# A change to a kernel

A Trainium2 kernel in raw Bass. Each change is traced through the code before it is run; then its result is given, and at the end why.

## The inputs

The reference program's inputs, by name, type and shape:

~~~text
r_dense_features: float32 [2048, 128]
ids: int32 [2048, 26]
tbl_0: float32 [1250, 128]
tbl_1: float32 [1000, 128]
tbl_2: float32 [1000, 128]
tbl_3: float32 [1000, 128]
tbl_4: float32 [125000, 128]
tbl_5: float32 [12500, 128]
tbl_6: float32 [1000, 128]
tbl_7: float32 [1000, 128]
tbl_8: float32 [1000, 128]
tbl_9: float32 [1000, 128]
tbl_10: float32 [12500, 128]
tbl_11: float32 [12500, 128]
tbl_12: float32 [12500, 128]
tbl_13: float32 [12500, 128]
tbl_14: float32 [1000, 128]
tbl_15: float32 [12500, 128]
tbl_16: float32 [1250, 128]
tbl_17: float32 [1250, 128]
tbl_18: float32 [1000, 128]
tbl_19: float32 [1250, 128]
tbl_20: float32 [12500, 128]
tbl_21: float32 [1250, 128]
tbl_22: float32 [12500, 128]
tbl_23: float32 [1250, 128]
tbl_24: float32 [1250, 128]
tbl_25: float32 [1000, 128]
W_top1: float32 [607, 512]
b_top1: float32 [512]
W_top2: float32 [512, 256]
b_top2: float32 [256]
W_top3: float32 [256, 1]
~~~

## The kernel

This version passes the check below.

~~~python
from contextlib import ExitStack
import numpy as np
import concourse.bass as bass
from concourse import mybir
F32 = mybir.dt.float32
F32R = mybir.dt.float32r
I32 = mybir.dt.int32
ALU = mybir.AluOpType
ACT = mybir.ActivationFunctionType
P = 128
D = 128
GROUP = 2 * P
ONEHOT = 6
QUAD = 4
BLOCK = 32
BANK = 512
def feature_order(rows):
    small = sorted(sorted(range(len(rows)), key=lambda f: (rows[f], f))[:ONEHOT])
    return [f for f in range(len(rows)) if f not in small], small
def pair_chunks(slots):
    return -(-(slots - 1) // QUAD)
def build_tower(nc, dense, ids, onehot_ids, tables, w1, b1, w2, b2, w3, y_out):
    SAMPLES = dense.shape[0]
    GROUPS = SAMPLES // GROUP
    NF = len(tables)
    SLOTS = NF + 1
    gathered_f, onehot_f = feature_order([t.shape[0] for t in tables])
    NX = 1 + len(gathered_f)
    PER = BANK // P
    NT = -(-NX // PER)
    BATCHES = [list(range(-(-NX * q // NT), -(-NX * (q + 1) // NT))) for q in range(NT)]
    NB = 2 * NT
    TABLE_ROWS = tables[onehot_f[0]].shape[0]
    assert all(tables[f].shape[0] == TABLE_ROWS for f in onehot_f)
    RC = 8
    RP = TABLE_ROWS // RC
    assert RP * RC == TABLE_ROWS and RP <= P
    HALVES = 2 * len(onehot_f)
    RING = 3
    NO = -(-len(onehot_f) // 2)
    PC = pair_chunks(SLOTS)
    KC = PC + 1
    H1, H2 = w1.shape[2], w2.shape[1]
    M1, M2 = H1 // P, H2 // P
    NG = SLOTS - 1
    NF_ROWS = SLOTS - 1
    RUNS = P // QUAD
    LHS = BLOCK * (QUAD - 1) + NF_ROWS
    PARTS = 4
    ACC_READY = M1 // 2 + 2
    IP = RUNS // PARTS
    assert M1 == 4 and HALVES % RING == 0 and IP * QUAD * NG <= 2 * BANK and BLOCK * QUAD == P
    STEPS = [("old", 0), ("old", 1), ("turn", 0), ("old", 2), ("turn", 1), ("old", 3),
             ("turn", 2), ("onehot", 0), ("turn", 3), ("onehot", 1),
             ("turn", 4), ("layer1", 0), ("layer1", 1), ("turn", 5), ("onehot", 2),
             ("turn", 6), ("layer1", 2), ("turn", 7), ("layer1", 3),
             ("turn", 8), ("new", 0), ("new", 1), ("turn", 9), ("new", 2), ("layer2", 0),
             ("turn", 10), ("new", 3), ("turn", 11), ("layer3", 0)]
    STEPS_FIRST = [("piece", 0), ("piece", 1), ("piece", 2), ("onehot", 0), ("turn", 0), ("piece", 3),
                   ("turn", 1), ("piece", 4), ("onehot", 1), ("piece", 5), ("turn", 2), ("onehot", 2),
                   ("piece", 6), ("turn", 3), ("piece", 7), ("turn", 4), ("piece", 8),
                   ("turn", 5), ("piece", 9), ("turn", 6), ("new", 0), ("new", 1),
                   ("piece", 10), ("turn", 7), ("new", 2), ("turn", 8), ("new", 3), ("turn", 9),
                   ("turn", 10), ("turn", 11)]
    STEPS_LAST = [("old", 0), ("old", 1), ("old", 2), ("old", 3), ("layer1", 0), ("layer1", 1),
                  ("layer1", 2), ("layer1", 3), ("layer2", 0), ("layer3", 0)]
    assert NB == 12 and NO == 3 and NT == 6
    def uses(steps):
        return [(kind, i // 2 if kind == "layer1" else i) for kind, i in steps
                if kind in ("onehot", "layer2", "layer3") or (kind == "layer1" and i % 2)]
    USES_FIRST, USES, USES_LAST = uses(STEPS_FIRST), uses(STEPS), uses(STEPS_LAST)
    assert len(USES_FIRST) % 2 == len(USES) % 2
    def acc_use(g, kind, i):
        which = (kind, i // 2 if kind == "layer1" else i)
        if isinstance(g, int) and g == 0:
            return USES_FIRST.index(which)
        order = USES_LAST if isinstance(g, int) and g == GROUPS else USES
        return g * len(USES) + (order.index(which) - len(USES) + len(USES_FIRST))
    def acc_place(g, kind, i):
        order = USES
        if isinstance(g, int) and g in (0, GROUPS):
            order = USES_FIRST if g == 0 else USES_LAST
        return order.index((kind, i // 2 if kind == "layer1" else i))
    def acc_bank(g, kind, i):
        return acc_place(g, kind, i) % 2
    def acc_distance(g, kind, i):
        place = acc_place(g, kind, i)
        return 2 if place >= 2 or len(USES) % 2 == 0 else 1 + 2 * place
    with ExitStack() as ctx:
        def sb(name, shape, dt=F32):
            return ctx.enter_context(nc.sbuf_tensor(name, shape, dt))
        def psum(name, shape):
            return ctx.enter_context(nc.psum_tensor(name, shape, F32))
        def sem(name):
            return ctx.enter_context(nc.semaphore(name))
        idx = sb("idx", [P, 2, NF], I32)
        rows = sb("rows", [P, 2, NX, D])
        feats = sb("feats", [P, 2, RUNS, QUAD, BLOCK])
        onehot_idx = sb("onehot_idx", [P, len(onehot_f), GROUP], I32)
        first_row = sb("first_row", [P, 1])
        first_row_i = sb("first_row_i", [P, 1], I32)
        onehot = sb("onehot", [P, RING, RC // 2, GROUP], F32R)
        table_high = sb("table_high", [P, len(onehot_f), RC, D], F32R)
        table_low = sb("table_low", [P, len(onehot_f), RC, D], F32R)
        w1_high = sb("w1_high", [P, KC, H1], F32R)
        w1_low = sb("w1_low", [P, KC, H1], F32R)
        w2_high = sb("w2_high", [P, M1, H2], F32R)
        w2_low = sb("w2_low", [P, M1, H2], F32R)
        w3_sb = sb("w3_sb", [P, M2])
        b1_sb = sb("b1_sb", [P, M1])
        b2_sb = sb("b2_sb", [P, M2])
        pairs = sb("pairs", [P, PC, GROUP])
        z_high = sb("z_high", [P, KC, GROUP], F32R)
        z_low = sb("z_low", [P, KC, GROUP], F32R)
        h1 = sb("h1", [P, M1, GROUP])
        h1_high = sb("h1_high", [P, M1, GROUP], F32R)
        h1_low = sb("h1_low", [P, M1, GROUP], F32R)
        h2 = sb("h2", [P, M2, GROUP])
        y_sb = sb("y_sb", [1, GROUP])
        ident = sb("ident", [P, P])
        STAGE = [rows[:, 1, NX - 2 * RC:NX - RC, :].rearrange("p x d -> p (x d)"),
                 rows[:, 1, NX - RC:NX, :].rearrange("p x d -> p (x d)"),
                 h1[:, :, :].rearrange("p m n -> p (m n)"),
                 pairs[:, 0:PC // 2 + 1, :].rearrange("p c n -> p (c n)")]
        IN_ROWS = 2
        TURNS = len(STAGE) - IN_ROWS
        second = h2[:, :, :].rearrange("p m n -> p (m n)")
        turned = psum("turned", [P, 2, BANK])
        gram = psum("gram", [P, 2, 2, BANK])
        acc = psum("acc", [P, 2, BANK])
        idx_in = [sem(f"idx_in{t}") for t in range(2)]
        dense_in = [sem(f"dense_in{t}") for t in range(2)]
        gathered = [[sem(f"gathered{t}_{q}") for q in range(NT)] for t in range(2)]
        onehot_idx_in = sem("onehot_idx_in")
        small_in = sem("small_in")
        second_in = sem("second_in")
        second_added = sem("second_added")
        piece_high_ready = sem("piece_high_ready")
        piece_ready = sem("piece_ready")
        ident_zero = sem("ident_zero")
        ident_ready = sem("ident_ready")
        numbers_made = sem("numbers_made")
        numbers_ready = sem("numbers_ready")
        cleared = sem("cleared")
        turned_ready = sem("turned_ready")
        turned_out = sem("turned_out")
        onehot_ready = sem("onehot_ready")
        onehot_used = sem("onehot_used")
        acc_ready = sem("acc_ready")
        acc_out = sem("acc_out")
        gram_ready = sem("gram_ready")
        gram_out_even = sem("gram_out_even")
        gram_out_odd = sem("gram_out_odd")
        idx_relative = sem("idx_relative")
        dense_high_ready = sem("dense_high_ready")
        dense_ready = sem("dense_ready")
        z_high_ready = sem("z_high_ready")
        z_ready = sem("z_ready")
        h1_even_out = sem("h1_even_out")
        h1_ready = sem("h1_ready")
        y_stored = sem("y_stored")
        pool_passed = sem("pool_passed")
        sp_passed = sem("sp_passed")
        act_passed = sem("act_passed")
        pieces = []
        for n, f in enumerate(onehot_f):
            pieces.append((tables[f].rearrange("(p c) d -> p c d", c=RC),
                           table_high[0:RP, n, :, :], table_low[0:RP, n, :, :]))
        for c in range(0, KC, 2):
            e = min(c + 2, KC)
            pieces.append((w1[c:e].rearrange("c p n -> p c n"), w1_high[:, c:e, :], w1_low[:, c:e, :]))
        DENSE_PIECE = len(pieces) - 1
        pieces.append((w2.rearrange("(c p) n -> p c n", p=P), w2_high[:, :, :], w2_low[:, :, :]))
        def staged(n):
            p, a, b = pieces[n][1].shape
            k = n if n < len(STAGE) else IN_ROWS + (n - IN_ROWS) % TURNS
            return STAGE[k][0:p, 0:a * b].rearrange("p (a b) -> p a b", b=b)
        piece_in = [sem(f"piece_in{n}") for n in range(len(pieces))]
        def slot_columns(t, first, count):
            whole = feats[:, t, :, :, :].rearrange("p i s x -> p x s i")
            return whole[:, first:first + count, :, :]
        def by_run(v):
            return v.rearrange("p x (s i) -> p x s i", i=RUNS)
        def gram_block(k, s, j):
            n = len(range(j, NG, QUAD))
            v = gram[BLOCK * s:BLOCK * s + NF_ROWS, k, :, 0:(IP // 2) * QUAD * NG]
            v = v.rearrange("p a (i x) -> p a i x", x=QUAD * NG)
            return v[:, :, :, s * NG + j:s * NG + j + QUAD * (n - 1) + 1:QUAD], n
        def pair_block(t, part, s, j, n):
            first = t * P + s * RUNS + part * IP
            v = pairs[BLOCK * j:BLOCK * j + NF_ROWS, 0:n, first:first + IP]
            return v.rearrange("p c (a i) -> p a i c", a=2)
        block = ctx.enter_context(nc.Block())
        @block.sync
        def _(sp):
            def load_piece(n):
                if n >= len(STAGE):
                    sp.wait_ge(piece_ready, n - TURNS + 1)
                sp.dma_start(staged(n), pieces[n][0]).then_inc(piece_in[n], 16)
            def load_tile(g, t):
                at = g * GROUP + t * P
                if not (isinstance(g, int) and g == 0):
                    at = sp.snap(at)
                    for q in range(NT):
                        n = len([x for x in BATCHES[q] if x])
                        sp.wait_ge(gathered[t][q], g * (16 * n))
                        sp.sem_inc(sp_passed, 1)
                sp.dma_start(idx[:, t, :], ids[bass.ds(at, P), :]).then_inc(idx_in[t], 16)
                if not (isinstance(g, int) and g == 0):
                    sp.wait_ge(turned_ready, g * NB + (t * NT + 1 - NB))
                    sp.sem_inc(sp_passed, 1)
                sp.dma_start(rows[:, t, 0, :], dense[bass.ds(at, P), :]).then_inc(dense_in[t], 16)
            def load_onehot_idx(g):
                at = g * GROUP
                if not (isinstance(g, int) and g == 0):
                    at = sp.snap(at)
                    sp.wait_ge(onehot_ready, g * HALVES)
                    sp.sem_inc(sp_passed, 1)
                src = onehot_ids[:, bass.ds(at, GROUP)].rearrange("(o k) b -> o k b", o=1)
                sp.dma_start(onehot_idx[:, :, :], src.to_broadcast([P, len(onehot_f), GROUP]))\
                  .then_inc(onehot_idx_in, 16)
            load_tile(0, 0)
            load_onehot_idx(0)
            for n in range(2):
                load_piece(n)
            load_tile(0, 1)
            for n in range(2, len(onehot_f)):
                load_piece(n)
            for n in range(len(onehot_f), len(pieces)):
                load_piece(n)
            sp.dma_start(second, w1[KC]).then_inc(second_in, 16)
            sp.dma_start(b1_sb[:, :], b1).then_inc(small_in, 16)
            sp.dma_start(b2_sb[:, :], b2).then_inc(small_in, 16)
            sp.dma_start(w3_sb[:, :], w3).then_inc(small_in, 16)
            with sp.Fori(1, GROUPS) as g:
                load_tile(g, 0)
                load_onehot_idx(g)
                load_tile(g, 1)
        @block.gpsimd
        def _(pool):
            pool.memset(ident[:, :], 0.0).then_inc(ident_zero, 1)
            pool.iota(first_row_i[:, :], pattern=[[0, 1]], base=0, channel_multiplier=RC)\
                .then_inc(numbers_made, 1)
            pool.wait_ge(ident_zero, 1)
            pool.affine_select(out=ident[:, :], in_=ident[:, :], compare_op=ALU.not_equal, fill=1.0,
                               base=0, pattern=[[-1, P]], channel_multiplier=1).then_inc(ident_ready, 1)
            def gather_group(g, first):
                for t in range(2):
                    pool.wait_ge(idx_in[t], g * 16 + 16)
                    if first and t == 1:
                        pool.wait_ge(piece_ready, IN_ROWS)
                    for q in range(NT):
                        if not first:
                            pool.wait_ge(turned_ready, g * NB + (t * NT + q + 1 - NB))
                            pool.sem_inc(pool_passed, 1)
                        for x in BATCHES[q]:
                            if x == 0:
                                continue
                            f = gathered_f[x - 1]
                            pool.indirect_dma_start(
                                out=rows[:, t, x, :], out_offset=None, in_=tables[f],
                                in_offset=bass.IndirectOffsetOnAxis(ap=idx[:, t, f:f + 1], axis=0),
                            ).then_inc(gathered[t][q], 16)
            gather_group(0, True)
            with pool.Fori(1, GROUPS) as g:
                gather_group(g, False)
        @block.tensor
        def _(pe):
            def transposes(g, b, first):
                t, q = divmod(b, NT)
                n = len([x for x in BATCHES[q] if x])
                if q == 0:
                    pe.wait_ge(dense_in[t], g * 16 + 16)
                pe.wait_ge(gathered[t][q], g * (16 * n) + 16 * n)
                if not (first and b < 2):
                    pe.wait_ge(turned_out, g * NB + (b - 1))
                for k, x in enumerate(BATCHES[q]):
                    last = pe.transpose(turned[:, b % 2, k * P:(k + 1) * P], rows[:, t, x, :], ident[:, :])
                last.then_inc(turned_ready, 1)
            def acc_free(g, kind, i, first):
                use = acc_use(g, kind, i)
                if not (first and use < 2):
                    pe.wait_ge(acc_out, use - acc_distance(g, kind, i) + 1)
            def onehot_bank(g, i, first):
                acc_free(g, "onehot", i, first)
                for n in range(2 * i, min(2 * i + 2, len(onehot_f))):
                    out = acc[:, acc_bank(g, "onehot", i), (n % 2) * GROUP:(n % 2 + 1) * GROUP]
                    if first:
                        pe.wait_ge(piece_ready, n + 1)
                    for h in range(2):
                        pe.wait_ge(onehot_ready, g * HALVES + (2 * n + h + 1))
                        for c in range(RC // 2):
                            for part, table in enumerate((table_high, table_low)):
                                last = pe.matmul(out, lhsT=table[0:RP, n, h * (RC // 2) + c, :],
                                                 rhs=onehot[0:RP, (2 * n + h) % RING, c, :],
                                                 start=(h == 0 and c == 0 and part == 0),
                                                 stop=(h == 1 and c == RC // 2 - 1 and part == 1))
                        last.then_inc(onehot_used, 1)
            def gram_part(g, t, part, first):
                tile_parts = g * (2 * PARTS) + (t * PARTS + part)
                if part == 0:
                    pe.wait_ge(turned_out, g * NB + (t + 1) * NT)
                    if t == 0:
                        pe.wait_ge(acc_out, acc_use(g, "onehot", NO - 1) + 1)
                k = part % 2
                if not (first and t == 0 and part < 2):
                    done = g * PARTS + (t * (PARTS // 2) + part // 2)
                    pe.wait_ge(gram_out_odd if k else gram_out_even, done)
                for i in range(IP):
                    a, b = divmod(i, IP // 2)
                    last = pe.matmul(gram[0:LHS, k, a, b * QUAD * NG:(b + 1) * QUAD * NG],
                                     lhsT=feats[:, t, part * IP + i, :, :].rearrange("p s x -> p (s x)")[:, 0:LHS],
                                     rhs=feats[:, t, part * IP + i, :, 1:SLOTS], start=True, stop=True)
                last.then_inc(gram_ready, 1)
            def passes(out, lhs, rhs, chunks, m):
                (lh, ll), (rh, rl) = lhs, rhs
                todo = [(a, b, c) for c in range(chunks) for a, b in ((lh, rh), (lh, rl), (ll, rh))]
                for n, (a, b, c) in enumerate(todo):
                    last = pe.matmul(out, lhsT=a[:, c, m * P:(m + 1) * P], rhs=b[:, c, :],
                                     start=(n == 0), stop=(n == len(todo) - 1))
                return last
            def layer1(g, m):
                if m == 0:
                    pe.wait_ge(z_ready, g * 2)
                if m % 2 == 0:
                    acc_free(g, "layer1", m, False)
                out = acc[:, acc_bank(g, "layer1", m), (m % 2) * GROUP:(m % 2 + 1) * GROUP]
                last = passes(out, (w1_high, w1_low), (z_high, z_low), KC, m)
                if m % 2:
                    last.then_inc(acc_ready, 1)
            def layer2(g):
                pe.wait_ge(h1_ready, g * M1)
                acc_free(g, "layer2", 0, False)
                for m in range(M2):
                    out = acc[:, acc_bank(g, "layer2", 0), m * GROUP:(m + 1) * GROUP]
                    last = passes(out, (w2_high, w2_low), (h1_high, h1_low), M1, m)
                last.then_inc(acc_ready, 1)
            def layer3(g):
                pe.wait_ge(acc_out, acc_use(g, "layer2", 0) + 1)
                for c in range(M2):
                    last = pe.matmul(acc[0:1, acc_bank(g, "layer3", 0), 0:GROUP], lhsT=w3_sb[:, c:c + 1],
                                     rhs=h2[:, c, :], start=(c == 0), stop=(c == M2 - 1))
                last.then_inc(acc_ready, 1)
            def step(g, what, first=False):
                kind, i = what
                if kind == "turn":
                    transposes(g, i, first)
                elif kind == "old":
                    gram_part(g - 1, 1, i, False)
                elif kind == "new":
                    gram_part(g, 0, i, first)
                elif kind == "onehot":
                    onehot_bank(g, i, first)
                elif kind == "layer1":
                    layer1(g, i)
                elif kind == "layer2":
                    layer2(g)
                elif kind == "layer3":
                    layer3(g)
            pe.wait_ge(ident_ready, 1)
            pe.wait_ge(cleared, 1)
            for what in STEPS_FIRST:
                step(0, what, True)
            pe.wait_ge(piece_ready, len(pieces))
            pe.wait_ge(small_in, 48)
            with pe.Fori(1, GROUPS) as g:
                for what in STEPS:
                    step(g, what)
            for what in STEPS_LAST:
                step(GROUPS, what)
        @block.scalar
        def _(act):
            def piece_high(n):
                high = pieces[n][1]
                act.wait_ge(piece_in[n], 16)
                if n == DENSE_PIECE:
                    act.wait_ge(second_added, 1)
                act.copy(high, staged(n)).then_inc(piece_high_ready, 1)
            def turned_move(g, b, first):
                t, q = divmod(b, NT)
                act.wait_ge(turned_ready, g * NB + (b + 1))
                if not first:
                    if q == 0:
                        act.wait_ge(gram_ready, g * (2 * PARTS) + (t - 1) * PARTS)
                        act.wait_ge(dense_ready, g * 2 + (t - 1))
                xs = BATCHES[q]
                act.copy(slot_columns(t, xs[0], len(xs)),
                         by_run(turned[:, b % 2, 0:len(xs) * P].rearrange("p (x b) -> p x b", b=P)))\
                   .then_inc(turned_out, 1)
            def onehot_move(g, i, first):
                ns = range(2 * i, min(2 * i + 2, len(onehot_f)))
                act.wait_ge(onehot_used, g * HALVES + (2 * ns[-1] + 2))
                if not first and i == 0:
                    act.wait_ge(gram_ready, g * (2 * PARTS))
                src = acc[:, acc_bank(g, "onehot", i), 0:len(ns) * GROUP].rearrange("p (n b) -> p n b", n=len(ns))
                for t in range(2):
                    last = act.copy(slot_columns(t, NX + ns[0], len(ns)), by_run(src[:, :, t * P:(t + 1) * P]))
                last.then_inc(acc_out, 1)
            def gram_move(g, t, part, first):
                act.wait_ge(gram_ready, g * (2 * PARTS) + (t * PARTS + part + 1))
                if first and part == 0:
                    act.wait_ge(cleared, 2)
                for s in range(QUAD):
                    for j in range(QUAD):
                        src, n = gram_block(0, s, j)
                        last = act.copy(pair_block(t, part, s, j, n), src)
                last.then_inc(gram_out_even, 1)
            def relu1(g, half):
                act.wait_ge(acc_ready, g * ACC_READY + (half + 1 - ACC_READY))
                for m in (2 * half, 2 * half + 1):
                    src = acc[:, acc_bank(g, "layer1", m), (m % 2) * GROUP:(m % 2 + 1) * GROUP]
                    act.activation(h1[:, m, :], src, ACT.Relu, bias=b1_sb[:, m:m + 1])
                    last = act.activation(h1_high[:, m, :], src, ACT.Relu, bias=b1_sb[:, m:m + 1])
                    if m % 2 == 0:
                        last.then_inc(h1_even_out, 1)
                last.then_inc(acc_out, 1)
            def relu2(g):
                act.wait_ge(acc_ready, g * ACC_READY - 1)
                for m in range(M2):
                    last = act.activation(h2[:, m, :], acc[:, acc_bank(g, "layer2", 0), m * GROUP:(m + 1) * GROUP],
                                          ACT.Relu, bias=b2_sb[:, m:m + 1])
                last.then_inc(acc_out, 1)
            def y_move(g, first):
                act.wait_ge(acc_ready, g * ACC_READY)
                if not first:
                    act.wait_ge(y_stored, g * 16 - 16)
                act.copy(y_sb[:, :], acc[0:1, acc_bank(g, "layer3", 0), 0:GROUP]).then_inc(acc_out, 1)
                at = (g - 1) * GROUP if isinstance(g, int) else act.snap((g - 1) * GROUP)
                act.wait_ge(acc_out, acc_use(g, "layer3", 0) + 1)
                act.sem_inc(act_passed, 1)
                act.dma_start(y_out[bass.ds(at, GROUP), :].rearrange("b o -> o b"), y_sb[:, :])\
                   .then_inc(y_stored, 16)
            def step(g, what, first=False):
                kind, i = what
                if kind == "turn":
                    turned_move(g, i, first)
                elif kind == "piece":
                    piece_high(i)
                elif kind == "old" and i % 2 == 0:
                    gram_move(g - 1, 1, i, g_is(g, 1))
                elif kind == "new" and i % 2 == 0:
                    gram_move(g, 0, i, first)
                elif kind == "onehot":
                    onehot_move(g, i, first)
                elif kind == "layer1" and i % 2:
                    relu1(g, i // 2)
                elif kind == "layer2":
                    relu2(g)
                elif kind == "layer3":
                    y_move(g, g_is(g, 1))
            def g_is(g, n):
                return isinstance(g, int) and g == n
            for what in STEPS_FIRST:
                step(0, what, True)
            act.wait_ge(small_in, 48)
            for what in STEPS:
                step(1, what)
            with act.Fori(2, GROUPS) as g:
                for what in STEPS:
                    step(g, what)
            for what in STEPS_LAST:
                step(GROUPS, what)
            act.wait_ge(y_stored, 16 * GROUPS)
        @block.vector
        def _(dve):
            dve.memset(feats[:, :, :, :, SLOTS:BLOCK], 0.0).then_inc(cleared, 1)
            dve.wait_ge(numbers_made, 1)
            dve.tensor_copy(first_row[:, :], first_row_i[:, :]).then_inc(numbers_ready, 1)
            dve.wait_ge(numbers_ready, 1)
            def piece_low(n):
                _, high, low = pieces[n]
                if n == DENSE_PIECE:
                    dve.wait_ge(piece_in[n], 16)
                    dve.wait_ge(second_in, 16)
                    last = staged(n)[:, high.shape[1] - 1, :]
                    dve.tensor_add(last, last, second).then_inc(second_added, 1)
                dve.wait_ge(piece_high_ready, n + 1)
                dve.tensor_sub(low, staged(n), high).then_inc(piece_ready, 1)
            def half_table(g, n, first):
                if n == 0:
                    dve.wait_ge(onehot_idx_in, g * 16 + 16)
                    dve.tensor_scalar(onehot_idx[:, :, :], onehot_idx[:, :, :], first_row[:, 0:1], None,
                                      ALU.subtract).then_inc(idx_relative, 1)
                    dve.wait_ge(idx_relative, g + 1)
                if not (first and n < RING):
                    dve.wait_ge(onehot_used, g * HALVES + (n - RING + 1))
                for c in range(RC // 2):
                    k = (n % 2) * (RC // 2) + c
                    last = dve.tensor_scalar(onehot[:, n % RING, c, :], onehot_idx[:, n // 2, :],
                                             float(k), None, ALU.is_equal)
                last.then_inc(onehot_ready, 1)
            def gram_move(g, t, part):
                dve.wait_ge(gram_ready, g * (2 * PARTS) + (t * PARTS + part + 1))
                for s in range(QUAD):
                    for j in range(QUAD):
                        src, n = gram_block(1, s, j)
                        last = dve.tensor_copy(pair_block(t, part, s, j, n), src)
                last.then_inc(gram_out_odd, 1)
            def layer1_done(g):
                return g * ACC_READY - 2
            def split_dense(g, t, first):
                dve.wait_ge(turned_out, g * NB + (t * NT + 1))
                if not first:
                    dve.wait_ge(acc_ready, layer1_done(g))
                mine = slice(t * P, (t + 1) * P)
                high, low = by_run(z_high[:, PC:KC, mine]), by_run(z_low[:, PC:KC, mine])
                dve.tensor_copy(high, slot_columns(t, 0, 1)).then_inc(dense_high_ready, 1)
                dve.wait_ge(dense_high_ready, g * 2 + (t + 1))
                dve.tensor_sub(low, slot_columns(t, 0, 1), high).then_inc(dense_ready, 1)
            def split_pairs(g, t):
                dve.wait_ge(gram_out_even, g * PARTS + (t + 1) * (PARTS // 2))
                dve.wait_ge(gram_out_odd, g * PARTS + (t + 1) * (PARTS // 2))
                mine = slice(t * P, (t + 1) * P)
                dve.tensor_copy(z_high[:, 0:PC, mine], pairs[:, :, mine]).then_inc(z_high_ready, 1)
                dve.wait_ge(z_high_ready, g * 2 + (t + 1))
                dve.tensor_sub(z_low[:, 0:PC, mine], pairs[:, :, mine], z_high[:, 0:PC, mine])\
                   .then_inc(z_ready, 1)
            def h1_split(g, m):
                if m % 2:
                    dve.wait_ge(acc_out, acc_use(g, "layer1", m) + 1)
                else:
                    dve.wait_ge(h1_even_out, g * (M1 // 2) + (m // 2 + 1 - M1 // 2))
                dve.tensor_sub(h1_low[:, m, :], h1[:, m, :], h1_high[:, m, :]).then_inc(h1_ready, 1)
            def step(g, what, first=False):
                kind, i = what
                if kind == "half":
                    half_table(g, i, first)
                elif kind == "next_half":
                    half_table(g + 1, i, False)
                elif kind == "piece":
                    piece_low(i)
                elif kind == "clear_pairs":
                    dve.wait_ge(piece_ready, len(pieces) - 1)
                    dve.memset(pairs[:, :, :], 0.0).then_inc(cleared, 1)
                    dve.wait_ge(cleared, 2)
                elif kind == "old":
                    gram_move(g - 1, 1, i)
                elif kind == "new":
                    gram_move(g, 0, i)
                elif kind == "split_old":
                    split_pairs(g - 1, 1)
                elif kind == "split_new":
                    split_pairs(g, 0)
                elif kind == "dense":
                    split_dense(g, i, first)
                elif kind == "h1":
                    h1_split(g, i)
            OWN_FIRST = [("piece", 0), ("half", 0), ("half", 1), ("piece", 1), ("half", 2), ("piece", 2),
                         ("half", 3), ("half", 4), ("piece", 3), ("half", 5), ("half", 6), ("piece", 4),
                         ("half", 7), ("half", 8), ("piece", 5), ("half", 9), ("half", 10), ("half", 11),
                         ("piece", 6), ("piece", 7), ("piece", 8), ("piece", 9),
                         ("clear_pairs", 0), ("piece", 10), ("new", 1), ("new", 3), ("dense", 0), ("dense", 1),
                         ("next_half", 0), ("next_half", 1), ("next_half", 2), ("split_new", 0)]
            OWN = [("old", 1), ("old", 3), ("half", 3), ("half", 4), ("half", 5), ("split_old", 0),
                   ("half", 6), ("half", 7), ("half", 8), ("half", 9), ("half", 10), ("h1", 0), ("h1", 1),
                   ("half", 11), ("h1", 2), ("h1", 3), ("dense", 0), ("new", 1), ("dense", 1),
                   ("next_half", 0), ("next_half", 1), ("next_half", 2), ("new", 3), ("split_new", 0)]
            OWN_END = [what for what in OWN if what[0] != "next_half"]
            OWN_LAST = [("old", 1), ("old", 3), ("split_old", 0), ("h1", 0), ("h1", 1), ("h1", 2), ("h1", 3)]
            for what in OWN_FIRST:
                step(0, what, True)
            with dve.Fori(1, GROUPS - 1) as g:
                for what in OWN:
                    step(g, what)
            for what in OWN_END:
                step(GROUPS - 1, what)
            for what in OWN_LAST:
                step(GROUPS, what)
def kernel(**inputs):
    import concourse.bacc as bacc
    from concourse.bass_utils import run_bass_kernel_spmd
    tables = [np.ascontiguousarray(inputs[f"tbl_{f}"]) for f in range(26)]
    gathered_f, onehot_f = feature_order([t.shape[0] for t in tables])
    slots = len(tables) + 1
    feature = [0] + [f + 1 for f in gathered_f + onehot_f]
    w1 = np.asarray(inputs["W_top1"])
    number = np.full((slots, slots), -1)
    number[np.triu_indices(slots, 1)] = np.arange(slots * (slots - 1) // 2)
    chunks = pair_chunks(slots)
    laid = np.zeros((chunks + 2, P, w1.shape[1]), w1.dtype)
    for g in range(1, slots):
        c, j = divmod(g - 1, QUAD)
        for f in range(g):
            a, b = sorted((feature[f], feature[g]))
            laid[c, BLOCK * j + f] = w1[D + number[a, b]]
    laid[chunks] = w1[0:D]
    laid[chunks + 1] = w1[w1.shape[0] - D:]
    ids = np.ascontiguousarray(inputs["ids"])
    arrays = {
        "dense": np.ascontiguousarray(inputs["r_dense_features"]),
        "ids": ids,
        "onehot_ids": np.ascontiguousarray(ids.T[onehot_f]),
        "w1": laid,
        "b1": np.ascontiguousarray(np.asarray(inputs["b_top1"]).reshape(-1, P).T),
        "w2": np.ascontiguousarray(inputs["W_top2"]),
        "b2": np.ascontiguousarray(np.asarray(inputs["b_top2"]).reshape(-1, P).T),
        "w3": np.ascontiguousarray(np.asarray(inputs["W_top3"]).reshape(-1, P).T),
    }
    for f, t in enumerate(tables):
        arrays[f"tbl_{f}"] = t
    nc = bacc.Bacc("TRN2", target_bir_lowering=False, num_devices=1)
    aps = {n: nc.dram_tensor(n, a.shape, mybir.dt.from_np(a.dtype), kind="ExternalInput").ap()
           for n, a in arrays.items()}
    y = nc.dram_tensor("y", (ids.shape[0], 1), F32, kind="ExternalOutput").ap()
    build_tower(nc, aps["dense"], aps["ids"], aps["onehot_ids"], [aps[f"tbl_{f}"] for f in range(26)],
                aps["w1"], aps["b1"], aps["w2"], aps["b2"], aps["w3"], y)
    result = run_bass_kernel_spmd(nc, [arrays], core_ids=[0])
    return result.results[0]["y"]
~~~

## The check

Each version is built for the chip and then run in the instruction-level simulator with its race detector on. The run must end, and the outputs must be finite and agree with the reference within bounds. A version can fail by a data race, a semaphore race, a deadlock, NaN or inf, wrong values, a read of memory that it has not written, or a refusal by the build. The simulator fills memory that was never written with NaN and refuses most reads of bytes that still belong to an earlier tile.

## Change 1, to the kernel above

~~~diff
--- before.py
+++ after.py
@@ -50,20 +50,19 @@
     ACC_READY = M1 // 2 + 2
     IP = RUNS // PARTS
     assert M1 == 4 and HALVES % RING == 0 and IP * QUAD * NG <= 2 * BANK and BLOCK * QUAD == P
-    STEPS = [("old", 0), ("old", 1), ("turn", 0), ("old", 2), ("turn", 1), ("old", 3),
-             ("turn", 2), ("onehot", 0), ("turn", 3), ("onehot", 1),
-             ("turn", 4), ("layer1", 0), ("layer1", 1), ("turn", 5), ("onehot", 2),
-             ("turn", 6), ("layer1", 2), ("turn", 7), ("layer1", 3),
-             ("turn", 8), ("new", 0), ("new", 1), ("turn", 9), ("new", 2), ("layer2", 0),
-             ("turn", 10), ("new", 3), ("turn", 11), ("layer3", 0)]
+    STEPS = [("old", 0), ("old", 1), ("turn", 0), ("old", 2), ("old", 3), ("turn", 1), ("split_old", 0),
+             ("onehot", 0), ("turn", 2), ("onehot", 1), ("turn", 3), ("layer1", 0),
+             ("turn", 4), ("layer1", 1), ("turn", 5), ("onehot", 2), ("turn", 6), ("layer1", 2),
+             ("turn", 7), ("layer1", 3), ("turn", 8), ("new", 0), ("turn", 9), ("new", 1), ("new", 2),
+             ("turn", 10), ("layer2", 0), ("new", 3), ("turn", 11), ("layer3", 0), ("split_new", 0)]
     STEPS_FIRST = [("piece", 0), ("piece", 1), ("piece", 2), ("onehot", 0), ("turn", 0), ("piece", 3),
-                   ("turn", 1), ("piece", 4), ("onehot", 1), ("piece", 5), ("turn", 2), ("onehot", 2),
-                   ("piece", 6), ("turn", 3), ("piece", 7), ("turn", 4), ("piece", 8),
-                   ("turn", 5), ("piece", 9), ("turn", 6), ("new", 0), ("new", 1),
-                   ("piece", 10), ("turn", 7), ("new", 2), ("turn", 8), ("new", 3), ("turn", 9),
-                   ("turn", 10), ("turn", 11)]
-    STEPS_LAST = [("old", 0), ("old", 1), ("old", 2), ("old", 3), ("layer1", 0), ("layer1", 1),
-                  ("layer1", 2), ("layer1", 3), ("layer2", 0), ("layer3", 0)]
+                   ("turn", 1), ("piece", 4), ("piece", 5), ("onehot", 1), ("piece", 6), ("turn", 2),
+                   ("piece", 7), ("onehot", 2), ("turn", 3), ("piece", 8), ("turn", 4), ("piece", 9),
+                   ("turn", 5), ("piece", 10), ("new", 0), ("new", 1), ("turn", 6), ("new", 2),
+                   ("turn", 7), ("new", 3), ("split_new", 0), ("turn", 8), ("turn", 9), ("turn", 10),
+                   ("turn", 11)]
+    STEPS_LAST = [("old", 0), ("old", 1), ("old", 2), ("old", 3), ("split_old", 0), ("layer1", 0),
+                  ("layer1", 1), ("layer1", 2), ("layer1", 3), ("layer2", 0), ("layer3", 0)]
     assert NB == 12 and NO == 3 and NT == 6
     def uses(steps):
         return [(kind, i // 2 if kind == "layer1" else i) for kind, i in steps
@@ -118,12 +117,13 @@
         h2 = sb("h2", [P, M2, GROUP])
         y_sb = sb("y_sb", [1, GROUP])
         ident = sb("ident", [P, P])
-        STAGE = [rows[:, 1, NX - 2 * RC:NX - RC, :].rearrange("p x d -> p (x d)"),
-                 rows[:, 1, NX - RC:NX, :].rearrange("p x d -> p (x d)"),
-                 h1[:, :, :].rearrange("p m n -> p (m n)"),
-                 pairs[:, 0:PC // 2 + 1, :].rearrange("p c n -> p (c n)")]
-        IN_ROWS = 2
-        TURNS = len(STAGE) - IN_ROWS
+        in_rows = [rows[:, 1, NX - k * RC:NX - k * RC + RC, :].rearrange("p x d -> p (x d)") for k in (2, 1)]
+        in_feats = [feats[:, 1, k * RC:(k + 1) * RC, :, :].rearrange("p i s x -> p (i s x)")
+                    for k in range(RUNS // RC)]
+        STAGE = in_rows + in_feats + [h1[:, :, :].rearrange("p m n -> p (m n)"),
+                                      pairs[:, 0:PC // 2 + 1, :].rearrange("p c n -> p (c n)")] + in_feats
+        IN_PAIRS = len(in_rows) + len(in_feats) + 1
+        assert RC * D == RC * QUAD * BLOCK
         second = h2[:, :, :].rearrange("p m n -> p (m n)")
         turned = psum("turned", [P, 2, BANK])
         gram = psum("gram", [P, 2, 2, BANK])
@@ -173,8 +173,7 @@
         pieces.append((w2.rearrange("(c p) n -> p c n", p=P), w2_high[:, :, :], w2_low[:, :, :]))
         def staged(n):
             p, a, b = pieces[n][1].shape
-            k = n if n < len(STAGE) else IN_ROWS + (n - IN_ROWS) % TURNS
-            return STAGE[k][0:p, 0:a * b].rearrange("p (a b) -> p a b", b=b)
+            return STAGE[n][0:p, 0:a * b].rearrange("p (a b) -> p a b", b=b)
         piece_in = [sem(f"piece_in{n}") for n in range(len(pieces))]
         def slot_columns(t, first, count):
             whole = feats[:, t, :, :, :].rearrange("p i s x -> p x s i")
@@ -194,8 +193,8 @@
         @block.sync
         def _(sp):
             def load_piece(n):
-                if n >= len(STAGE):
-                    sp.wait_ge(piece_ready, n - TURNS + 1)
+                if n > IN_PAIRS:
+                    sp.wait_ge(piece_ready, n - IN_PAIRS + len(in_rows))
                 sp.dma_start(staged(n), pieces[n][0]).then_inc(piece_in[n], 16)
             def load_tile(g, t):
                 at = g * GROUP + t * P
@@ -248,7 +247,7 @@
                 for t in range(2):
                     pool.wait_ge(idx_in[t], g * 16 + 16)
                     if first and t == 1:
-                        pool.wait_ge(piece_ready, IN_ROWS)
+                        pool.wait_ge(piece_ready, len(in_rows))
                     for q in range(NT):
                         if not first:
                             pool.wait_ge(turned_ready, g * NB + (t * NT + q + 1 - NB))
@@ -314,10 +313,11 @@
                 last.then_inc(gram_ready, 1)
             def passes(out, lhs, rhs, chunks, m):
                 (lh, ll), (rh, rl) = lhs, rhs
-                todo = [(a, b, c) for c in range(chunks) for a, b in ((lh, rh), (lh, rl), (ll, rh))]
-                for n, (a, b, c) in enumerate(todo):
-                    last = pe.matmul(out, lhsT=a[:, c, m * P:(m + 1) * P], rhs=b[:, c, :],
-                                     start=(n == 0), stop=(n == len(todo) - 1))
+                for c in range(chunks):
+                    for a, b in ((lh, rh), (lh, rl), (ll, rh)):
+                        last = pe.matmul(out, lhsT=a[:, c, m * P:(m + 1) * P], rhs=b[:, c, :],
+                                         start=(c == 0 and b is rh and a is lh),
+                                         stop=(c == chunks - 1 and a is ll))
                 return last
             def layer1(g, m):
                 if m == 0:
@@ -329,11 +329,16 @@
                 if m % 2:
                     last.then_inc(acc_ready, 1)
             def layer2(g):
-                pe.wait_ge(h1_ready, g * M1)
                 acc_free(g, "layer2", 0, False)
                 for m in range(M2):
                     out = acc[:, acc_bank(g, "layer2", 0), m * GROUP:(m + 1) * GROUP]
-                    last = passes(out, (w2_high, w2_low), (h1_high, h1_low), M1, m)
+                    for c in range(M1):
+                        if m == 0:
+                            pe.wait_ge(h1_ready, g * M1 + (c + 1 - M1))
+                        for a, b in ((w2_high, h1_high), (w2_high, h1_low), (w2_low, h1_high)):
+                            last = pe.matmul(out, lhsT=a[:, c, m * P:(m + 1) * P], rhs=b[:, c, :],
+                                             start=(c == 0 and a is w2_high and b is h1_high),
+                                             stop=(c == M1 - 1 and a is w2_low))
                 last.then_inc(acc_ready, 1)
             def layer3(g):
                 pe.wait_ge(acc_out, acc_use(g, "layer2", 0) + 1)
@@ -363,6 +368,7 @@
                 step(0, what, True)
             pe.wait_ge(piece_ready, len(pieces))
             pe.wait_ge(small_in, 48)
+            pe.wait_ge(cleared, 3)
             with pe.Fori(1, GROUPS) as g:
                 for what in STEPS:
                     step(g, what)
@@ -383,6 +389,8 @@
                     if q == 0:
                         act.wait_ge(gram_ready, g * (2 * PARTS) + (t - 1) * PARTS)
                         act.wait_ge(dense_ready, g * 2 + (t - 1))
+                elif b == NT:
+                    act.wait_ge(piece_ready, len(pieces))
                 xs = BATCHES[q]
                 act.copy(slot_columns(t, xs[0], len(xs)),
                          by_run(turned[:, b % 2, 0:len(xs) * P].rearrange("p (x b) -> p x b", b=P)))\
@@ -430,10 +438,19 @@
                 act.sem_inc(act_passed, 1)
                 act.dma_start(y_out[bass.ds(at, GROUP), :].rearrange("b o -> o b"), y_sb[:, :])\
                    .then_inc(y_stored, 16)
+            def split_pairs(g, t):
+                act.wait_ge(gram_out_even, g * PARTS + (t + 1) * (PARTS // 2))
+                act.wait_ge(gram_out_odd, g * PARTS + (t + 1) * (PARTS // 2))
+                mine = slice(t * P, (t + 1) * P)
+                act.copy(z_high[:, 0:PC, mine], pairs[:, :, mine]).then_inc(z_high_ready, 1)
             def step(g, what, first=False):
                 kind, i = what
                 if kind == "turn":
                     turned_move(g, i, first)
+                elif kind == "split_old":
+                    split_pairs(g - 1, 1)
+                elif kind == "split_new":
+                    split_pairs(g, 0)
                 elif kind == "piece":
                     piece_high(i)
                 elif kind == "old" and i % 2 == 0:
@@ -463,7 +480,7 @@
             act.wait_ge(y_stored, 16 * GROUPS)
         @block.vector
         def _(dve):
-            dve.memset(feats[:, :, :, :, SLOTS:BLOCK], 0.0).then_inc(cleared, 1)
+            dve.memset(feats[:, 0, :, :, SLOTS:BLOCK], 0.0).then_inc(cleared, 1)
             dve.wait_ge(numbers_made, 1)
             dve.tensor_copy(first_row[:, :], first_row_i[:, :]).then_inc(numbers_ready, 1)
             dve.wait_ge(numbers_ready, 1)
@@ -508,11 +525,8 @@
                 dve.wait_ge(dense_high_ready, g * 2 + (t + 1))
                 dve.tensor_sub(low, slot_columns(t, 0, 1), high).then_inc(dense_ready, 1)
             def split_pairs(g, t):
-                dve.wait_ge(gram_out_even, g * PARTS + (t + 1) * (PARTS // 2))
-                dve.wait_ge(gram_out_odd, g * PARTS + (t + 1) * (PARTS // 2))
+                dve.wait_ge(z_high_ready, g * 2 + (t + 1))
                 mine = slice(t * P, (t + 1) * P)
-                dve.tensor_copy(z_high[:, 0:PC, mine], pairs[:, :, mine]).then_inc(z_high_ready, 1)
-                dve.wait_ge(z_high_ready, g * 2 + (t + 1))
                 dve.tensor_sub(z_low[:, 0:PC, mine], pairs[:, :, mine], z_high[:, 0:PC, mine])\
                    .then_inc(z_ready, 1)
             def h1_split(g, m):
@@ -530,9 +544,12 @@
                 elif kind == "piece":
                     piece_low(i)
                 elif kind == "clear_pairs":
-                    dve.wait_ge(piece_ready, len(pieces) - 1)
+                    dve.wait_ge(piece_ready, IN_PAIRS + 1)
                     dve.memset(pairs[:, :, :], 0.0).then_inc(cleared, 1)
-                    dve.wait_ge(cleared, 2)
+                elif kind == "clear_feats":
+                    dve.wait_ge(piece_ready, len(pieces))
+                    dve.memset(feats[:, 1, :, :, SLOTS:BLOCK], 0.0).then_inc(cleared, 1)
+                    dve.wait_ge(cleared, 3)
                 elif kind == "old":
                     gram_move(g - 1, 1, i)
                 elif kind == "new":
@@ -545,12 +562,13 @@
                     split_dense(g, i, first)
                 elif kind == "h1":
                     h1_split(g, i)
-            OWN_FIRST = [("piece", 0), ("half", 0), ("half", 1), ("piece", 1), ("half", 2), ("piece", 2),
+            OWN_FIRST = [("half", 0), ("piece", 0), ("half", 1), ("piece", 1), ("half", 2), ("piece", 2),
                          ("half", 3), ("half", 4), ("piece", 3), ("half", 5), ("half", 6), ("piece", 4),
-                         ("half", 7), ("half", 8), ("piece", 5), ("half", 9), ("half", 10), ("half", 11),
-                         ("piece", 6), ("piece", 7), ("piece", 8), ("piece", 9),
-                         ("clear_pairs", 0), ("piece", 10), ("new", 1), ("new", 3), ("dense", 0), ("dense", 1),
-                         ("next_half", 0), ("next_half", 1), ("next_half", 2), ("split_new", 0)]
+                         ("half", 7), ("half", 8), ("piece", 5), ("half", 9), ("piece", 6), ("half", 10),
+                         ("half", 11), ("piece", 7), ("clear_pairs", 0), ("piece", 8), ("piece", 9),
+                         ("piece", 10), ("clear_feats", 0), ("new", 1), ("new", 3), ("dense", 0),
+                         ("split_new", 0), ("next_half", 0), ("next_half", 1), ("next_half", 2),
+                         ("dense", 1)]
             OWN = [("old", 1), ("old", 3), ("half", 3), ("half", 4), ("half", 5), ("split_old", 0),
                    ("half", 6), ("half", 7), ("half", 8), ("half", 9), ("half", 10), ("h1", 0), ("h1", 1),
                    ("half", 11), ("h1", 2), ("h1", 3), ("dense", 0), ("new", 1), ("dense", 1),
~~~

### Trace

1. The diff, in order.
 - `STEPS`, `STEPS_FIRST`, `STEPS_LAST`: the PE/ACT order changes and `split_old`/`split_new` enter.
 - `STAGE`: two slices of `rows`, four of `feats[:, 1]`, `h1`, `pairs`, then the `feats` slices again. `staged(n)` uses `STAGE[n]`.
 - `load_piece`: waits on `piece_ready` for `n > IN_PAIRS`.
 - Pool: a constant is renamed.
 - `passes`, `layer2`: loops rewritten, with `h1_ready` waited for per chunk.
 - PE: new wait `cleared >= 3`.
 - ACT: `turned_move` gains a wait at `b == NT`; ACT takes over the copy to `z_high`.
 - DVE: the first memset covers only `feats[:, 0]`; `split_pairs` loses its copy; `clear_pairs` waits differently; `clear_feats` is added; `OWN_FIRST` is reordered.

2. Counts. There are 26 tables, so `SLOTS = 27`, `PC = 7`, `KC = 8`, `NX = 21`. Pieces 0 to 5 are tables, 6 to 9 are `w1`, 10 is `w2`, so there are 11. `DENSE_PIECE = 9`. With `RUNS // RC = 4`, `IN_PAIRS = 2 + 4 + 1 = 7`. Pieces 2 to 5 lie in runs 0-7, 8-15, 16-23 and 24-31 of `feats[:, 1]`, piece 6 in `h1`, piece 7 in `pairs`, and pieces 8 to 10 in the first three `feats` slices again. Each slice holds 8*4*32 = 1024 elements per partition, and a piece needs 1024 (8*128, 2*512, 4*256). The shapes fit.

3. Does slot reuse wait for the previous occupant? Piece 8 waits for `piece_ready >= 8 - 7 + 2 = 3`, which is piece 2's low part done. Pieces 9 and 10 wait for 4 and 5, matching pieces 3 and 4. The DVE's subtract follows `piece_high_ready >= n + 1`, so both readers have finished. Piece against piece is closed.

4. Who else writes `feats[:, 1]` in the first group? There are three writers: `turned_move` for t = 1, `clear_feats`, and `onehot_move`. The first has `elif b == NT: act.wait_ge(piece_ready, len(pieces))`, which puts blocks 6 to 11 behind all eleven pieces. `clear_feats` has the same wait. Those two close.

5. `onehot_move` is unchanged: `for t in range(2): last = act.copy(slot_columns(t, NX + ns[0], len(ns)), ...)`. It writes both tiles. For i = 0, `slot_columns(1, 21, 2)` is `feats[:, 1, i, s, 21:23]` over all 32 runs and 4 values of s, on 128 partitions. That crosses all four staged slices, elements 21 and 22 of every 32. What orders it against the pieces?

6. Its wait is `onehot_used >= g * HALVES + (2 * ns[-1] + 2)`, which is 4 for g = 0. ACT's order is piece 0, piece 1, piece 2, onehot 0, turn 0, piece 3. Before onehot 0, ACT has waited for `piece_in[0..2]` only. The PE increments `onehot_used` after `piece_ready >= 1` and `>= 2` and after halves 0 to 3. The DVE makes half 3 after `("piece", 2)`, so piece 2's readers are ordered before the copy. Piece 3 is not: `piece_low(3)` comes after half 4 and waits for `piece_high_ready >= 4`, which ACT raises only after onehot 0.

7. SP issues pieces 2 to 7 with no wait, since `n > IN_PAIRS` first holds at 8. Piece 3's DMA therefore writes `feats[:, 1, 8:16]` while ACT's copy writes slots 21 and 22 of those runs. The only signal of that DMA is `piece_in[3]`, and ACT waits for it two entries later, in `piece_high(3)`. The Trainium skill's DMA page states that the ordering available to a kernel is the completion semaphore, and that nothing orders DMAs across the 16 engines. Pieces 0 to 2 landing thus says nothing about piece 3. Pieces 4 and 5 stand the same way. This pair of writes has no order on any schedule.

8. Could the partition ranges be disjoint? Table pieces use `0:RP` with RP at least 1, and the copy uses all 128 partitions, so they overlap. Could the x range miss the stage? A run is 4*32 contiguous elements fully covered by the slice, so slots 21 and 22 are inside.

9. Values suffer as well: if piece 3 landed first, the copy would damage it before `piece_high(3)`. Pieces 8 to 10 later overwrite the one-hot slots of tile 1 in runs 0 to 23, and nothing rewrites those slots before group 0's tile 1 goes to `gram_part`. That is a second, later consequence of the same overlap.

10. Could a deadlock come first? Half 3 needs `onehot_used >= 1`, which follows half 0 and piece 0, both earlier in `OWN_FIRST`. The PE starts onehot 0 on `cleared >= 1` and needs `piece_ready >= 2` for n = 1; piece 1 precedes half 2. Half 4 needs 2. So onehot 0 completes and ACT reaches its copy. Later, DVE piece 9 adds `second` before ACT waits for `second_added`, and ACT has passed turn 4 by then. No cycle appears before the overlap.

11. Remaining places.
 - `split_pairs` on ACT waits for both gram counters before reading `pairs`, and the DVE subtract waits for `z_high_ready`, which implies them.
 - For group reuse of `z_high`, ACT has passed the `acc_ready` waits of layer 1 before `split_new`; `split_old` is later still.
 - `layer2` waits for `h1_ready >= g*4 - 3 + c`; its last wait is g*4, the old value. The PE keeps this before both m passes.
 - `cleared` goes 1, 2, 3 from one engine. The removed wait for 2 falls under the later wait for 3 before `("new", 1)`, and ACT keeps its `cleared >= 2`.
 - `USES` is still 7 long and `USES_FIRST` 3, so the accumulator parity assertion holds.
 - `start` and `stop` in `passes` fall on the same first and last matmuls as before.

12. Weighing: the overlap of the first one-hot copy with the in-flight table DMAs is met early in group 0 and is unordered on every schedule. The damaged values follow from it and are visible only at the output. The race detector should report ACT's write to `feats[:, 1]` against the DMA of piece 3, 4 or 5, so the forecast is a data race.

Verdict before the run: it fails with a data race (chance of passing: 3 in 100).

### Result

The version failed with a data race.

~~~text
RaceCondition: Single-core race (core 0)
WRITE(feats) without proper synchronization with prior op WRITE(feats) that updates piece_in3 to 16, but this WRITE only waited on piece_in3 >= 0. The prior op is SDMA packets on HWDGE queue of SP (qSPDynamicHW) engines 0,1,2,3,4 (#8 on engine 0).
Prior Instruction I-60 :  SP DMACopy out=[dt.float32@feats_set+5120:[[8192, 125], [1, 1024]]] in=[dt.float32@tbl_6_set:[[1024, 125], [1, 1024]]] queue=qSPDynamicHW mode=Copy oob_is_err=True cce_op=AluOpType.bypass single_packet=False ant_dge_precooked=True  update:S[piece_in3]+=16
Current Instruction I-1333 : ACT TensorCopy out=[dt.float32@feats_set+4117:[[8192, 128], [1, 2], [32, 4], [128, 32]]] in=[dt.float32@acc_set+128:[[1024, 128], [256, 2], [1, 128]]]  update:S[acc_out]++1
~~~

## Trying a fix

Steps 5 to 7 found it: I-60 is piece 3's load, base 5120 being run 8 of `feats[:, 1]`; I-1333 is `onehot_move(0, 0, True)` for t = 1, base 4117 being slot 21. `piece_in3 >= 0` means ACT has no wait on that load yet.

~~~diff
--- before.py
+++ after.py
@@ -58,6 +58,7 @@
     STEPS_FIRST = [("piece", 0), ("piece", 1), ("piece", 2), ("onehot", 0), ("turn", 0), ("piece", 3),
                    ("turn", 1), ("piece", 4), ("piece", 5), ("onehot", 1), ("piece", 6), ("turn", 2),
-                   ("piece", 7), ("onehot", 2), ("turn", 3), ("piece", 8), ("turn", 4), ("piece", 9),
-                   ("turn", 5), ("piece", 10), ("new", 0), ("new", 1), ("turn", 6), ("new", 2),
+                   ("piece", 7), ("turn", 3), ("piece", 8), ("turn", 4), ("piece", 9),
+                   ("turn", 5), ("piece", 10), ("onehot_out", 0), ("onehot_out", 1), ("onehot", 2),
+                   ("onehot_out", 2), ("new", 0), ("new", 1), ("turn", 6), ("new", 2),
                    ("turn", 7), ("new", 3), ("split_new", 0), ("turn", 8), ("turn", 9), ("turn", 10),
                    ("turn", 11)]
@@ -399,4 +400,6 @@
                 ns = range(2 * i, min(2 * i + 2, len(onehot_f)))
                 act.wait_ge(onehot_used, g * HALVES + (2 * ns[-1] + 2))
+                if first:
+                    act.wait_ge(cleared, 3)
                 if not first and i == 0:
                     act.wait_ge(gram_ready, g * (2 * PARTS))
@@ -458,5 +461,5 @@
                 elif kind == "new" and i % 2 == 0:
                     gram_move(g, 0, i, first)
-                elif kind == "onehot":
+                elif kind == ("onehot_out" if first else "onehot"):
                     onehot_move(g, i, first)
                 elif kind == "layer1" and i % 2:
@@ -566,6 +569,6 @@
                          ("half", 3), ("half", 4), ("piece", 3), ("half", 5), ("half", 6), ("piece", 4),
                          ("half", 7), ("half", 8), ("piece", 5), ("half", 9), ("piece", 6), ("half", 10),
-                         ("half", 11), ("piece", 7), ("clear_pairs", 0), ("piece", 8), ("piece", 9),
-                         ("piece", 10), ("clear_feats", 0), ("new", 1), ("new", 3), ("dense", 0),
+                         ("piece", 7), ("clear_pairs", 0), ("piece", 8), ("piece", 9),
+                         ("piece", 10), ("clear_feats", 0), ("half", 11), ("new", 1), ("new", 3), ("dense", 0),
                          ("split_new", 0), ("next_half", 0), ("next_half", 1), ("next_half", 2),
                          ("dense", 1)]
~~~

All three first-group copies now follow `cleared >= 3`, which follows all eleven pieces, so no load can race with them or overwrite their slots. The new risk is deadlock: one-hot bank 2 waits for `acc_out >= 1`, now after piece 10. Half 11 therefore follows `clear_feats`, half 10 needs only `onehot_used >= 8`, and turns 3 to 5 precede bank 2 on the PE. No cycle remains; a hidden second fault is the main doubt. Chance of passing: 88 in 100.

The patched version passed the check.

The pass bears out steps 5 to 7, on the simulator only; the patched version was not run on a chip. The patch cures the fault and keeps the staging in `feats`. It gives up the overlap of the first group's one-hot copies with the pieces, tile 0's included, and delays one-hot 2's matmuls. The `b == NT` guard in `turned_move` is now implied by `cleared >= 3`; no run tested a hunk alone.

## Why change 1 failed

The rule is the one from the Trainium skill's DMA page that step 7 uses: data has landed only at the full completion count. Before the change these lines were safe because `STAGE` held only `rows`, `h1` and `pairs`, which `onehot_move` never writes. A chip would be harmed by the code in either order (not run): the copy spoils the staged table, or the table overwrites one-hot columns.

The trace in hindsight. The trace's forecast was right, and steps 5 to 7 decided it.

Step 9 is false at "Pieces 8 to 10 later overwrite": piece 8 waits only for `piece_ready` 3, which half 3 already follows, so its DMA may precede the one-hot 0 copy. Pieces 9 and 10 do follow that copy, but the copies for one-hot 1 and 2 have no order with them in either direction, so they may rewrite their slots afterwards. The patched version closes this too, since its first-group copies follow all eleven pieces.

Step 11 is false at "The PE keeps this before both m passes": the `h1_ready` waits stand inside the m = 0 pass, one before each chunk, and all four precede only m = 1.

The failing run stopped at the race and left the later steps untested. The patched version keeps the lines that step 11 covers, and it passed.

To carry over. When a buffer is borrowed as staging for loads, list every writer of it on every engine, including copies that loop over both tiles, and check that each is ordered, directly or through other waits, either after the borrowing DMA's full completion and the readers of its data, or before that DMA is issued, with the last use of what the writer wrote also before it. A guard on one writer does not by itself cover the others.
